# Cross-attention stage: a small scratch column and an added one-column GpSimd operation in the score-clipping loop

A Trainium2 kernel in raw Bass, reviewed for correctness before it was run.

## The reference

~~~python
import numpy as np
import jax
import jax.numpy as jnp
def _softmax(x, axis=-1):
    return jax.nn.softmax(x, axis=axis)
def _gelu(x):
    return jax.nn.gelu(x, approximate=True)
def _silu(x):
    return jax.nn.silu(x)
def _sigmoid(x):
    return jax.nn.sigmoid(x)
def _layernorm(x, axis=-1, eps=1e-05):
    m = jnp.mean(x, axis=axis, keepdims=True)
    v = jnp.var(x, axis=axis, keepdims=True)
    return (x - m) / jnp.sqrt(v + eps)
def _scatter_add(tgt, idx, src, axis=0):
    return tgt.at[idx].add(src)
def _segment_sum(src, seg, n):
    return jax.ops.segment_sum(src, seg, n)
kernel_name = 'mk_decoder_postln_d1_seqx_r4_039735'
def setup_inputs(seed: int=0):
    np.random.seed(seed)
    _w = jnp.asarray
    def _rec_inputs():
        import jax
        import jax.numpy as jnp
        _rk = jax.random.key(seed)
        x = -0.0005207 + 1.001 * jax.random.normal(jax.random.fold_in(_rk, 1), (8, 512, 256), jnp.float32)
        _lenS = 512 - jax.random.randint(jax.random.fold_in(_rk, 7), (8,), 0, max(1, 512 // 4) + 1, jnp.int32)
        _lenS2 = 1024 - jax.random.randint(jax.random.fold_in(_rk, 8), (8,), 0, max(1, 1024 // 4) + 1, jnp.int32)
        _ctx_1024P = jax.random.normal(jax.random.fold_in(_rk, 11), (8, 16, 256), jnp.float32)
        _ctx_1024c = jax.random.dirichlet(jax.random.fold_in(_rk, 511), 0.3 * jnp.ones((16,), jnp.float32), (8, 1024))
        _ctx_1024t = jnp.einsum('bsk,bkd->bsd', _ctx_1024c, _ctx_1024P)
        _ctx_1024t = _ctx_1024t * jax.lax.rsqrt(jnp.mean(jnp.square(_ctx_1024t)) + 1e-12) * 0.953939
        ctx_1024 = -1.52775e-05 + 0.999936 * (_ctx_1024t + 0.3 * jax.random.normal(jax.random.fold_in(_rk, 611), (8, 1024, 256), jnp.float32))
        return (x, ctx_1024)
    x, ctx_1024 = _rec_inputs()
    def _L0_attn_setup():
        import jax, jax.numpy as jnp
        import numpy as np
        S, B, D = (512, 2, 256)
        H, HD = (16, 64)
        SCALE = 1.0 / HD ** 0.5
        key = jax.random.key(seed)
        ks = jax.random.split(key, 7)
        std = 1.0 / np.sqrt(D)
        return {'inputs': jax.random.normal(ks[0], (S, B, D), dtype=jnp.float32), 'Wkv': jax.random.uniform(ks[1], (D, 2 * H * HD), jnp.float32, -std, std), 'bkv': jax.random.uniform(ks[2], (2 * H * HD,), jnp.float32, -std, std), 'Wq': jax.random.uniform(ks[3], (D, H * HD), jnp.float32, -std, std), 'bq': jax.random.uniform(ks[4], (H * HD,), jnp.float32, -std, std), 'Wp': jax.random.uniform(ks[5], (H * HD, D), jnp.float32, -std, std), 'bp': jax.random.uniform(ks[6], (D,), jnp.float32, -std, std)}
    _L0_attn_all = _L0_attn_setup()
    _L0_attn_in = {k: v for k, v in _L0_attn_all.items() if k in ('Wkv', 'bkv', 'Wq', 'bq', 'Wp', 'bp')}
    del _L0_attn_all
    def _L0_xattn_setup():
        import jax, jax.numpy as jnp
        import numpy as np
        DIM = 256
        HEADS = 16
        DHEAD = 64
        INNER = HEADS * DHEAD
        EPS = 1e-05
        def layer_norm(x, g, b):
            mu = jnp.mean(x, axis=-1, keepdims=True)
            var = jnp.mean(jnp.square(x - mu), axis=-1, keepdims=True)
            return (x - mu) * jax.lax.rsqrt(var + EPS) * g + b
        def apply_rope(x, cos, sin):
            d2 = x.shape[-1] // 2
            x1, x2 = (x[..., :d2], x[..., d2:])
            return jnp.concatenate([x1 * cos - x2 * sin, x2 * cos + x1 * sin], axis=-1)
        key = jax.random.key(seed)
        ks = jax.random.split(key, 10)
        B, N, S = (8, 64, 1024)
        latents = jax.random.normal(ks[0], (B, N, DIM), dtype=jnp.float32)
        context = jax.random.normal(ks[1], (B, S, DIM), dtype=jnp.float32)
        cos = jax.random.uniform(ks[2], (S, DHEAD // 2), dtype=jnp.float32)
        sin = jax.random.uniform(ks[3], (S, DHEAD // 2), dtype=jnp.float32)
        init = lambda k, shp, fan_in: jax.random.normal(k, shp, dtype=jnp.float32) / np.sqrt(fan_in)
        return {'latents': latents, 'context': context, 'cos': cos, 'sin': sin, 'ln_lat_g': jnp.ones((DIM,), jnp.float32), 'ln_lat_b': jnp.zeros((DIM,), jnp.float32), 'ln_ctx_g': jnp.ones((DIM,), jnp.float32), 'ln_ctx_b': jnp.zeros((DIM,), jnp.float32), 'Wq': init(ks[4], (DIM, INNER), DIM), 'Wkv': init(ks[5], (DIM, 2 * INNER), DIM), 'Wo': init(ks[6], (INNER, DIM), INNER), 'bo': jnp.zeros((DIM,), jnp.float32)}
    _L0_xattn_all = _L0_xattn_setup()
    _L0_xattn_in = {k: v for k, v in _L0_xattn_all.items() if k in ('cos', 'sin', 'ln_lat_g', 'ln_lat_b', 'ln_ctx_g', 'ln_ctx_b', 'Wq', 'Wkv', 'Wo', 'bo')}
    del _L0_xattn_all
    def _L0_ffn_setup():
        import jax, jax.numpy as jnp
        import numpy as np
        B, S, D = (2, 512, 256)
        H = 512
        E = 8
        K = 2
        HS = 512 * 1
        SCALE = 1.0 / float(np.sqrt(D))
        key = jax.random.key(seed)
        ks = jax.random.split(key, 9)
        init = 0.02
        return {'x': jax.random.normal(ks[0], (B, S, D), dtype=jnp.float32), 'Wr': jax.random.normal(ks[1], (D, E), dtype=jnp.float32) * init, 'rb': jnp.zeros((E,), dtype=jnp.float32), 'W1': jax.random.normal(ks[2], (E, D, H), dtype=jnp.float32) * init, 'W2': jax.random.normal(ks[3], (E, H, D), dtype=jnp.float32) * init, 'W3': jax.random.normal(ks[4], (E, D, H), dtype=jnp.float32) * init, 'Ws1': jax.random.normal(ks[5], (D, HS), dtype=jnp.float32) * init, 'Ws2': jax.random.normal(ks[6], (HS, D), dtype=jnp.float32) * init, 'Ws3': jax.random.normal(ks[7], (D, HS), dtype=jnp.float32) * init}
    _L0_ffn_all = _L0_ffn_setup()
    _L0_ffn_in = {k: v for k, v in _L0_ffn_all.items() if k in ('Wr', 'rb', 'W1', 'W2', 'W3', 'Ws1', 'Ws2', 'Ws3')}
    del _L0_ffn_all
    return {'x': x, 'ctx_1024': ctx_1024, 'L0_attn_Wkv': _L0_attn_in['Wkv'], 'L0_attn_bkv': _L0_attn_in['bkv'], 'L0_attn_Wq': _L0_attn_in['Wq'], 'L0_attn_bq': _L0_attn_in['bq'], 'L0_attn_Wp': _L0_attn_in['Wp'], 'L0_attn_bp': _L0_attn_in['bp'], 'L0_xattn_cos': _L0_xattn_in['cos'], 'L0_xattn_sin': _L0_xattn_in['sin'], 'L0_xattn_ln_lat_g': _L0_xattn_in['ln_lat_g'], 'L0_xattn_ln_lat_b': _L0_xattn_in['ln_lat_b'], 'L0_xattn_ln_ctx_g': _L0_xattn_in['ln_ctx_g'], 'L0_xattn_ln_ctx_b': _L0_xattn_in['ln_ctx_b'], 'L0_xattn_Wq': _L0_xattn_in['Wq'], 'L0_xattn_Wkv': _L0_xattn_in['Wkv'], 'L0_xattn_Wo': _L0_xattn_in['Wo'], 'L0_xattn_bo': _L0_xattn_in['bo'], 'L0_ffn_Wr': _L0_ffn_in['Wr'], 'L0_ffn_rb': _L0_ffn_in['rb'], 'L0_ffn_W1': _L0_ffn_in['W1'], 'L0_ffn_W2': _L0_ffn_in['W2'], 'L0_ffn_W3': _L0_ffn_in['W3'], 'L0_ffn_Ws1': _L0_ffn_in['Ws1'], 'L0_ffn_Ws2': _L0_ffn_in['Ws2'], 'L0_ffn_Ws3': _L0_ffn_in['Ws3']}
def reference(x, ctx_1024, L0_attn_Wkv, L0_attn_bkv, L0_attn_Wq, L0_attn_bq, L0_attn_Wp, L0_attn_bp, L0_xattn_cos, L0_xattn_sin, L0_xattn_ln_lat_g, L0_xattn_ln_lat_b, L0_xattn_ln_ctx_g, L0_xattn_ln_ctx_b, L0_xattn_Wq, L0_xattn_Wkv, L0_xattn_Wo, L0_xattn_bo, L0_ffn_Wr, L0_ffn_rb, L0_ffn_W1, L0_ffn_W2, L0_ffn_W3, L0_ffn_Ws1, L0_ffn_Ws2, L0_ffn_Ws3):
    import jax
    import jax.numpy as jnp
    def _L0_attn_ref(inputs, Wkv, bkv, Wq, bq, Wp, bp):
        import jax, jax.numpy as jnp
        import numpy as np
        S, B, D = (512, 2, 256)
        H, HD = (16, 64)
        SCALE = 1.0 / HD ** 0.5
        s, b, _ = inputs.shape
        kv = inputs @ Wkv + bkv
        k, v = jnp.split(kv, 2, axis=-1)
        q = inputs @ Wq + bq
        k = k.reshape(s, b, H, HD)
        q = q.reshape(s, b, H, HD)
        v = v.reshape(s, b, H, HD)
        attn = jnp.einsum('sbhd,tbhd->bhst', q, k) * SCALE
        attn = jax.nn.softmax(attn, axis=-1)
        attn_vec = jnp.einsum('bhst,tbhd->sbhd', attn, v)
        attn_vec = attn_vec.reshape(s, b, H * HD)
        return attn_vec @ Wp + bp
    def _L0_xattn_ref(latents, context, cos, sin, ln_lat_g, ln_lat_b, ln_ctx_g, ln_ctx_b, Wq, Wkv, Wo, bo):
        import jax, jax.numpy as jnp
        import numpy as np
        DIM = 256
        HEADS = 16
        DHEAD = 64
        INNER = HEADS * DHEAD
        EPS = 1e-05
        def layer_norm(x, g, b):
            mu = jnp.mean(x, axis=-1, keepdims=True)
            var = jnp.mean(jnp.square(x - mu), axis=-1, keepdims=True)
            return (x - mu) * jax.lax.rsqrt(var + EPS) * g + b
        def apply_rope(x, cos, sin):
            d2 = x.shape[-1] // 2
            x1, x2 = (x[..., :d2], x[..., d2:])
            return jnp.concatenate([x1 * cos - x2 * sin, x2 * cos + x1 * sin], axis=-1)
        b, n, _ = latents.shape
        s = context.shape[1]
        lat = layer_norm(latents, ln_lat_g, ln_lat_b)
        ctx = layer_norm(context, ln_ctx_g, ln_ctx_b)
        q = (lat @ Wq).reshape(b, n, HEADS, DHEAD).transpose(0, 2, 1, 3)
        kv = ctx @ Wkv
        k, v = jnp.split(kv, 2, axis=-1)
        k = k.reshape(b, s, HEADS, DHEAD).transpose(0, 2, 1, 3)
        v = v.reshape(b, s, HEADS, DHEAD).transpose(0, 2, 1, 3)
        k = apply_rope(k, cos[None, None], sin[None, None])
        scale = DHEAD ** (-0.5)
        attn = jnp.einsum('bhnd,bhsd->bhns', q, k) * scale
        attn = jnp.clip(attn, -11.0, 11.0)
        attn = jax.nn.softmax(attn, axis=-1)
        out = jnp.einsum('bhns,bhsd->bhnd', attn, v)
        out = out.transpose(0, 2, 1, 3).reshape(b, n, INNER)
        return out @ Wo + bo
    def _L0_ffn_ref(x, Wr, rb, W1, W2, W3, Ws1, Ws2, Ws3):
        import jax, jax.numpy as jnp
        import numpy as np
        B, S, D = (2, 512, 256)
        H = 512
        E = 8
        K = 2
        HS = 512 * 1
        SCALE = 1.0 / float(np.sqrt(D))
        logits = jnp.einsum('bsd,de->bse', x, Wr) * SCALE
        _, idx = jax.lax.top_k(logits + rb, K)
        gathered = jnp.take_along_axis(logits, idx, axis=-1)
        w = jax.nn.softmax(gathered, axis=-1)
        w_full = jnp.sum(jax.nn.one_hot(idx, E, dtype=x.dtype) * w[..., None], axis=-2)
        h = jnp.einsum('bsd,edh->bseh', x, W1) * jax.nn.silu(jnp.einsum('bsd,edh->bseh', x, W3))
        expert_out = jnp.einsum('bseh,ehd->bsed', h, W2)
        out = jnp.einsum('bsed,bse->bsd', expert_out, w_full)
        hs = jnp.einsum('bsd,dh->bsh', x, Ws1) * jax.nn.silu(jnp.einsum('bsd,dh->bsh', x, Ws3))
        out = out + jnp.einsum('bsh,hd->bsd', hs, Ws2)
        return out
    x = _layernorm(x + _L0_attn_ref(x, L0_attn_Wkv, L0_attn_bkv, L0_attn_Wq, L0_attn_bq, L0_attn_Wp, L0_attn_bp), axis=-1)
    x = _layernorm(x + _L0_xattn_ref(x, ctx_1024, L0_xattn_cos, L0_xattn_sin, L0_xattn_ln_lat_g, L0_xattn_ln_lat_b, L0_xattn_ln_ctx_g, L0_xattn_ln_ctx_b, L0_xattn_Wq, L0_xattn_Wkv, L0_xattn_Wo, L0_xattn_bo), axis=-1)
    x = _layernorm(x + _L0_ffn_ref(x, L0_ffn_Wr, L0_ffn_rb, L0_ffn_W1, L0_ffn_W2, L0_ffn_W3, L0_ffn_Ws1, L0_ffn_Ws2, L0_ffn_Ws3), axis=-1)
    return x
_drawn_inputs = setup_inputs
def setup_inputs(seed=0):
    import zlib
    import numpy as np
    out = dict(_drawn_inputs(seed))
    spreads = {'L0_xattn_ln_lat_g': (1.0, 0.6),
     'L0_xattn_ln_lat_b': (0.0, 0.65),
     'L0_xattn_ln_ctx_g': (1.0, 0.2),
     'L0_xattn_ln_ctx_b': (0.0, 0.1),
     'L0_xattn_bo': (0.0, 0.1),
     'L0_ffn_rb': (0.0, 0.417)}
    factors = {'L0_attn_bq': 8.0,
     'L0_xattn_cos': 5.764,
     'L0_xattn_sin': 5.726,
     'L0_ffn_Wr': 7.468,
     'L0_ffn_W1': 3.363,
     'L0_ffn_W2': 3.362,
     'L0_ffn_W3': 3.397,
     'L0_ffn_Ws1': 3.009,
     'L0_ffn_Ws2': 2.985,
     'L0_ffn_Ws3': 3.021}
    for name, (base, spread) in spreads.items():
        noise = np.random.default_rng([zlib.crc32(name.encode()), seed]).standard_normal(out[name].shape)
        drawn = base * np.exp(spread * noise) if base else spread * noise
        out[name] = jnp.asarray(drawn.astype(out[name].dtype))
    for name, factor in factors.items():
        out[name] = (out[name] * factor).astype(out[name].dtype)
    return out
~~~

## The kernel before

This version passed the check below.

Parts that the change does not touch are left out, as marked.

~~~python
import math
from contextlib import ExitStack
import concourse.bass as bass
from concourse import mybir
P = 128
F32 = mybir.dt.float32
F32R = mybir.dt.float32r
BF16 = mybir.dt.bfloat16
U32 = mybir.dt.uint32
ALU = mybir.AluOpType
ACT = mybir.ActivationFunctionType
AX = mybir.AxisListType
EPS = 1e-5
S, B, D = 8, 512, 256
H, HD = 16, 64
INNER = H * HD
CTX = 1024
SCALE = float(HD) ** -0.5
CLIP = 11.0
E, FF = 8, 512
KD = D // P
PAIRS = H // 2
ROUTED = (2 * S * B + E * 511) // 512 * 512
# ... lines 24 to 51 left out
class Weights:
    def __init__(self, nc, ctx, name, raw, loaded, parts):
        self.raw, self.loaded, self.parts = raw, loaded, parts
        self.hi_done = ctx.enter_context(nc.semaphore(f"{name}_hi_done"))
        self.lo_done = ctx.enter_context(nc.semaphore(f"{name}_lo_done"))
# ... lines 57 to 65 left out
def self_attention(nc, x, Wkv, bkv, Wq, bq, Wp, bp, x1_dram, ident, identb, raw, loaded, load_next):
    CH, TT, BI = 8, 4, 16
    BIG = 1e30
    with ExitStack() as ctx:
        def sb(name, shape, dt=F32):
            return ctx.enter_context(nc.sbuf_tensor(name, shape, dt))
        def sem(name):
            return ctx.enter_context(nc.semaphore(name))
# ... lines 74 to 84 left out
        bp_sb = sb("a_bp", [P, D])
        mhalf = sb("a_mhalf", [P, TT])
        xt = sb("a_xt", [P, 2, TT, D])
        xT = [sb(f"a_xT_{n}", [P, KD, TT * P], F32R) for n in "hl"]
        QT = sb("a_QT", [P, PAIRS, TT * P])
        KB = sb("a_KB", [P, PAIRS, TT, 2 * P])
        V = sb("a_V", [P, TT, INNER])
# ... lines 92 to 95 left out
        PT = sb("a_PT", [P, H, P])
        OT = [sb(f"a_OT_{n}", [P, PAIRS, P], F32R) for n in "hl"]
# ... lines 98 to 103 left out
        ps = ctx.enter_context(nc.psum_tensor("a_ps", [P, 8, 512], F32))
        EARLY = 5
        S_PARTS = 4
# ... lines 107 to 141 left out
        with nc.Block() as block:
# ... lines 143 to 178 left out
            def _(pool):
                pool.memset(KB[:, :, :, :], 0.0).then_inc(consts, 1)
                pool.memset(mneg[:, :], -BIG).then_inc(consts, 1)
                pool.memset(same16[:, :], 0.0).then_inc(consts, 1)
                pool.memset(mhalf[:, :], -0.5).then_inc(consts, 1)
                pool.wait_ge(consts, 4)
                k = 4
# ... lines 186 to 198 left out
                with pool.Fori(0, CH // 2) as i:
                    for half in range(2):
                        c = 2 * i + half
                        wait_filled(pool, ("x", 1), c)
                        for t in range(TT):
                            pool.tensor_tensor(xt[:, half, t], xt[:, half, t], bp_sb[:, :], ALU.add
                                               ).then_inc(biased, 1)
                        for t in range(TT):
# ... lines 207 to 214 left out
                            if t:
                                pool.wait_ge(var_ready, c * TT + t)
                                pool.tensor_tensor(rs[:, :], ve[:, :], mhalf[:, 0:1], ALU.pow).then_inc(rstd_ready, 1)
                        pool.wait_ge(var_ready, c * TT + TT)
                        pool.tensor_tensor(rs[:, :], ve[:, :], mhalf[:, 0:1], ALU.pow).then_inc(rstd_ready, 1)
            def fill(key, mm):
                mm.then_inc(filled[slots.slot(key)], 1)
# ... lines 222 to 365 left out
            def _(dve):
                LINKS = 5 * TT
# ... lines 368 to 374 left out
                def keys(c, n):
                    wait_filled(dve, ("proj", n), c)
                    for hh in range(2):
                        ins = dve.tensor_scalar(
                            KB[hh * HD:(hh + 1) * HD, n, :, hh * P:(hh + 1) * P],
                            bank(("proj", n))[hh * HD:(hh + 1) * HD].rearrange("p (t n) -> p t n", t=TT),
                            bk_sb[hh * HD:(hh + 1) * HD, n:n + 1], None, ALU.add)
                    ins.then_inc(drained[slots.slot(("proj", n))], 1)
                weights.split_lo(dve, 0)
# ... lines 384 to 395 left out
                with dve.Fori(0, CH // 2) as i:
                    for half in range(2):
# ... lines 398 to 403 left out
                        def values(ns):
                            for n in ns:
                                wait_filled(dve, ("proj", n), c)
                                t, h2 = (n - 16) // 2, (n - 16) % 2
                                dve.tensor_tensor(V[:, t, h2 * 512:(h2 + 1) * 512], bank(("proj", n)),
                                                  bv_sb[:, h2 * 512:(h2 + 1) * 512], ALU.add
                                                  ).then_inc(drained[slots.slot(("proj", n))], 1)
                        def compact_scores(t, parts=range(4)):
# ... lines 412 to 425 left out
                        def normalise(t):
                            dve.wait_ge(exped, c * TT + t + 1)
                            link(dve.tensor_reduce(den[:, :], Sc[:, t % 2], AX.X, ALU.add))
                            link(dve.reciprocal(den[:, :], den[:, :]))
                            dve.tensor_tensor(Sc[:, t % 2], Sc[:, t % 2], den[:, :].unsqueeze(2).broadcast_to([P, H, S]),
# ... lines 431 to 440 left out
                        def residual(t):
                            wait_filled(dve, ("y", t), c)
                            dve.wait_ge(biased, c * TT + t + 1)
                            ins = dve.tensor_tensor(y[:, t % 2], bank(("y", t))[:, 0:D], xt[:, half, t], ALU.add)
                            slot = slots.slot(("y", t))
                            ins.then_inc(drained[slot], 1)
                            dve.wait_ge(drained[slot], slots.drained(("y", t), c))
                            link(dve.bn_stats(st[:, :], y[:, t % 2]))
                            dve.sem_inc(stats_taken, 1)
                            link(dve.bn_aggr(mv[:, :], st[:, :]))
                            dve.tensor_scalar(ve[:, :], mv[:, 1:2], EPS, None, ALU.add).then_inc(var_ready, 1)
                        def norm(t):
                            dve.wait_ge(rstd_ready, c * TT + t + 1)
                            if t == 0:
                                dve.wait_ge(stored[half], i * (16 * S))
                            dve.tensor_scalar(x1t[:, half, t], y[:, t % 2], mv[:, 0:1], rs[:, :], ALU.subtract,
                                              ALU.mult).then_inc(x1_ready, 1)
                        for n in range(EARLY, 8):
                            keys(c, n)
                        for t in range(2):
                            compact_scores(t)
                            values([16 + 4 * t])
                            normalise(t)
                            values(range(17 + 4 * t, 20 + 4 * t))
                        for t in range(TT):
                            if t:
                                residual(t - 1)
                            if t + 2 < TT:
                                compact_scores(t + 2, (0, 1))
                            elif t == 2:
                                x_lo(c + 1)
                            else:
                                keys(c + 1, 2)
                            lo_of_o(t)
                            if t:
                                norm(t - 1)
                            if t + 2 < TT:
                                compact_scores(t + 2, (2, 3))
                                normalise(t + 2)
                            else:
                                for n in ((0, 1) if t == 2 else range(3, EARLY)):
                                    keys(c + 1, n)
                        residual(TT - 1)
                        norm(TT - 1)
                        assert made[0] == LINKS
def cross_attention(nc, x1_dram, context, cos, sin, lg, lb, cg, cb, bo, x2_dram, ident, identr, raw, loaded):
    NT, CT = B // P, CTX // P
    HG, PG = H // 2, PAIRS // 2
    LO, HI = math.exp(-CLIP), math.exp(CLIP)
    with ExitStack() as ctx:
        def sb(name, shape, dt=F32):
            return ctx.enter_context(nc.sbuf_tensor(name, shape, dt))
        def sem(name):
            return ctx.enter_context(nc.semaphore(name))
        wq = [sb(f"b_wq_{n}", [P, KD * INNER], F32R) for n in "hl"]
        wk = [sb(f"b_wk_{n}", [P, KD * INNER], F32R) for n in "hl"]
        wv = [sb(f"b_wv_{n}", [P, KD * INNER], F32R) for n in "hl"]
        wo = [sb(f"b_wo_{n}", [P, PAIRS * D], F32R) for n in "hl"]
        weights = Weights(nc, ctx, "b_w", raw, loaded, (wk, wv, wq, wo))
        cos_sb = sb("b_cos", [P, CT, HD // 2])
        sin_sb = sb("b_sin", [P, CT, 2, HD // 2])
        ones = sb("b_ones", [P, HD])
        gam = sb("b_gam", [P, 2, KD])
        bet = sb("b_bet", [P, 2, KD])
        bo_sb = sb("b_bo", [P, D])
        mhalf = sb("b_mhalf", [P, CT + NT])
        rows = sb("b_rows", [P, CT + NT, D])
        x1 = sb("b_x1", [P, NT, D])
        cT = [sb(f"b_cT_{n}", [P, KD, CTX], F32R) for n in "hl"]
        lT = [sb(f"b_lT_{n}", [P, KD, B], F32R) for n in "hl"]
        KT = sb("b_KT", [P, HG, CTX], F32R)
        V = raw[:, 2:4, :].rearrange("p a n -> p (a n)").rearrange("p (t n) -> p t n", t=CT)
        QQ = sb("b_QQ", [P, 2, 2, 2, B], F32R)
        OT = [sb(f"b_OT_{n}", [P, PG, B], F32R) for n in "hl"]
        probs = raw[:, 0:2, :].rearrange("p a n -> p (a n)").rearrange("p (s n) -> p s n", s=4)
        def at_step(j, hh):
            return 2 * ((j + 1) % 2) + hh
        krot = probs[:, 0, :].rearrange("p (a n) -> p a n", a=2)
        kswap = probs[:, 1, 0:HG * HD]
        knat = QQ[:, 1].rearrange("p a b n -> p (a b n)").rearrange("p (t n) -> p t n", t=2)
        acc = sb("b_acc", [P, 2, 2, B])
        r = sb("b_r", [P, B])
        o = sb("b_o", [P, B])
        zc = sb("b_zc", [P, 512])
        zl = [probs[:, 3, 0:B], probs[:, 3, B:2 * B]]
        st = sb("b_st", [P, CT + NT, 6])
        mv = sb("b_mv", [P, CT + NT, 2])
        ve = sb("b_ve", [P, CT + NT])
        rs = sb("b_rs", [P, CT + NT])
        ps = ctx.enter_context(nc.psum_tensor("b_ps", [P, 8, 512], F32))
        Q0_AT = 5
        def cx_step(p):
            return 3 if p + 1 < PG else 1
        banks = {"A": 0, "B": 2, 4: 4, 5: 5, 6: 6, 7: 7}
        order = []
        for g in range(2):
            for t in range(CT):
                order.append((("kv", g, t), "BA"[t % 2] if t <= Q0_AT else "AB"[t % 2]))
                if g == 0 and t < KD:
                    order.append((("lx", t), 6 + t))
                if t == Q0_AT:
                    order.append((("q", g, 0), "B"))
                if t >= 2:
                    order += [(("kt", g, t - 2, a), 4 + 2 * (t % 2) + a) for a in range(2)]
            order += [(("s", g, 0, 0, hh), "AB"[hh]) for hh in range(2)]
            order += [(("kt", g, CT - 2, a), 4 + a) for a in range(2)]
            for p in range(PG):
                for j in range(4):
                    if (p, j) != (PG - 1, 3):
                        pn, jn = (p, j + 1) if j < 3 else (p + 1, 0)
                        order += [(("s", g, pn, jn, hh), "AB"[hh]) for hh in range(2)]
                    if (p, j) == (0, 0):
                        order += [(("kt", g, CT - 1, a), 6 + a) for a in range(2)]
                    if j == 0:
                        if p:
                            order.append((("sum", g, p - 1), 6))
                        if p + 1 < PG:
                            order.append((("q", g, p + 1), 7 if p else 5))
                        order.append((("o", g, p), 4 + p % 2))
                    if g == 1 and j == cx_step(p):
                        order.append((("cx", p), 7))
            order += [(("sum", g, PG - 1), 6), (("y", g, 0), 7), (("y", g, 1), 4)]
        slots = Slots(order, {"A": 2, "B": 2}, ("o", "cx"))
        filled = {s: sem(f"b_filled{s}") for s in banks}
        drained = {s: sem(f"b_drained{s}") for s in banks}
        consts = sem("b_consts")
        consts_in = sem("b_consts_in")
        ctx_in = sem("b_ctx_in")
        lat_in = sem("b_lat_in")
        x1_in = sem("b_x1_in")
        cx_turned = sem("b_cx_turned")
        q_ready = sem("b_q_ready")
# ... lines 573 to 613 left out
        ZB = 2 * KD
        ZN = ZB + KD
        ROWS = CT + NT
        NCONST = 4
        with nc.Block() as block:
# ... lines 619 to 621 left out
                sp.dma_start(rows[:, CT:ROWS, :], x1_dram[0].rearrange("(t p) d -> p t d", p=P)).then_inc(lat_in, 16)
                for half in (0, 1):
                    sp.dma_start(sin_sb[:, :, half, :], sin.rearrange("(t p) n -> p t n", p=P)).then_inc(consts_in, 16)
                sp.dma_start(cos_sb[:, :, :], cos.rearrange("(t p) n -> p t n", p=P)).then_inc(consts_in, 16)
                for n, (g_in, b_in) in enumerate(((cg, cb), (lg, lb))):
                    sp.dma_start(gam[:, n, :], g_in.rearrange("(k p) -> p k", p=P), allow_slow_non_contiguous=True
                                 ).then_inc(consts_in, 16)
                    sp.dma_start(bet[:, n, :], b_in.rearrange("(k p) -> p k", p=P), allow_slow_non_contiguous=True
                                 ).then_inc(consts_in, 16)
                sp.dma_start(bo_sb[:, :], bo.partition_broadcast(P)).then_inc(consts_in, 16)
                def load(what, b):
                    dst, src, done = {"context": (rows[:, 0:CT, :], context, ctx_in),
                                      "latents": (rows[:, CT:ROWS, :], x1_dram, lat_in),
                                      "residual": (x1[:, :, :], x1_dram, x1_in)}[what]
                    sp.dma_start(dst, src[bass.ds(b, 1)].rearrange("a (t p) d -> p (a t) d", p=P)).then_inc(done, 16)
                def spread(b, g, p):
                    n = g * PG + p
                    sp.wait_ge(qh_ready, b * (2 * PG) + n + 1)
                    for hh in range(2):
                        here, there = slice(hh * HD, (hh + 1) * HD), slice((1 - hh) * HD, (2 - hh) * HD)
                        sp.dma_start(QQ[there, n % 2, hh, 0, :].bitcast(F32), QQ[here, n % 2, hh, 0, :].bitcast(F32)
                                     ).then_inc(q_spread, 16)
                with sp.Fori(0, S) as b:
                    sp.wait_ge(z_ready, ZB + b * ZN)
                    load("context", (b + 1) % S)
                    sp.wait_ge(stored, b * 16)
                    load("residual", b)
                    sp.wait_ge(z_ready, ZB + b * ZN + KD)
                    load("latents", (b + 1) % S)
                    for g in range(2):
                        for p in range(PG):
                            spread(b, g, p)
                    sp.wait_ge(out_ready, (b + 1) * NT)
                    sp.dma_start(x2_dram[bass.ds(b, 1)].rearrange("a (t p) d -> p (a t) d", p=P), x1[:, :, :]
                                 ).then_inc(stored, 16)
                sp.wait_ge(stored, 16 * S)
            @block.gpsimd
            def _(pool):
                pool.memset(ones[:, :], 1.0).then_inc(consts, 1)
                pool.memset(mhalf[:, :], -0.5).then_inc(consts, 1)
                pool.wait_ge(consts, 2)
                pool.wait_ge(var_ready, 1)
                pool.tensor_tensor(rs[:, :], ve[:, :], mhalf[:, :], ALU.pow).then_inc(rstd_ready, 1)
                pool.wait_ge(consts_in, 16 * 8)
                pool.tensor_scalar(sin_sb[:, :, 0, :], sin_sb[:, :, 0, :], -1.0, None, ALU.mult).then_inc(consts, 1)
                pool.wait_ge(consts, 3)
                pool.sem_inc(consts, 1)
                with pool.Fori(0, S) as b:
                    for g in range(2):
                        for t in range(CT):
                            pool.wait_ge(kh_ready, b * (2 * CT) + (g * CT + t + 1))
                            nat = knat[:, t % 2, :].rearrange("p (q x n) -> p q x n", x=4, n=HD)
                            pool.tensor_tensor(nat[:, :, 1:3, :],
                                               krot[:, t % 2, :].rearrange("p (q a n) -> p q a n", a=2, n=HD),
                                               nat[:, :, 0::3, :].bitcast(F32), ALU.subtract).then_inc(knat_ready, 1)
                        if g == 0:
                            pool.wait_ge(x1_in, (b + 1) * 16)
                            pool.tensor_tensor(x1[:, :, :], x1[:, :, :],
                                               bo_sb[:, :].unsqueeze(1).broadcast_to([P, NT, D]), ALU.add
                                               ).then_inc(biased, 1)
                        for p in range(PG):
                            for j in range(4):
                                for hh in range(2):
                                    pr = probs[:, at_step(j, hh), :]
                                    wait_drained(pool, ("s", g, p, j, hh), b)
                                    pool.tensor_scalar(pr, pr, HI, LO, ALU.min, ALU.max).then_inc(clipped, 1)
                                if (g, p, j) == (1, 0, 0):
                                    pool.wait_ge(var_ready, 2 * b + 2)
                                    pool.tensor_tensor(rs[:, :], ve[:, :], mhalf[:, :], ALU.pow).then_inc(rstd_ready, 1)
                    pool.wait_ge(var_ready, 2 * b + 3)
                    pool.tensor_tensor(rs[:, 0:NT], ve[:, 0:NT], mhalf[:, 0:NT], ALU.pow).then_inc(rstd_ready, 1)
            def scores(pe, b, g, p, j):
                n = g * PG + p
                for hh in range(2):
                    key = ("s", g, p, j, hh)
                    wait_free(pe, key, b)
                    if j == 0 and hh == 0:
                        pe.wait_ge(q_spread, b * (32 * 2 * PG) + 32 * (n + 1))
                        pe.wait_ge(q_ready, b * (2 * PG) + n + 1)
                    if p == 0:
                        for a in range(2):
                            wait_drained(pe, ("kt", g, 2 * j + 1, a), b)
                            wait_drained(pe, ("kt", g, 2 * j, a), b)
                    for a in range(2):
                        t = 2 * j + a
                        pe.matmul(bank(key, a), KT[:, 2 * p + hh, t * P:(t + 1) * P], QQ[:, n % 2, hh, 0, :],
                                  start=True, stop=False)
                for a in range(2):
                    for hh in range(2):
                        t, own = 2 * j + a, slice(hh * HD, (hh + 1) * HD)
                        mm = pe.matmul(bank(("s", g, p, j, hh), a), KT[own, 2 * p + hh, t * P:(t + 1) * P],
                                       QQ[own, n % 2, hh, 1, :], start=False, stop=True)
                        if a == 1:
                            fill(("s", g, p, j, hh), mm)
            def queries(pe, b, g, p):
                key = ("q", g, p)
                wait_free(pe, key, b)
                col = (g * PG + p) * P
                terms = [u for k in range(KD) for u in three_terms(
                    wq[0][:, k * INNER + col:k * INNER + col + P], wq[1][:, k * INNER + col:k * INNER + col + P],
                    lT[0][:, k, :], lT[1][:, k, :])]
                for a, (lhsT, rhs) in enumerate(terms):
                    mm = pe.matmul(bank(key), lhsT, rhs, start=(a == 0), stop=(a == len(terms) - 1))
                fill(key, mm)
            def sums(pe, b, g, p):
                key = ("sum", g, p)
                wait_free(pe, key, b)
                pe.wait_ge(acc_ready, b * (16 * PG) + (step(g, p, 3) + 1) * 2)
                for hh in range(2):
                    mm = pe.matmul(bank(key)[hh * HD:(hh + 1) * HD, :], ones[:, :], acc[:, p % 2, hh, :],
                                   start=True, stop=True)
                fill(key, mm)
            def keys_values(pe, b, g, t):
                key = ("kv", g, t)
                wait_free(pe, key, b)
                if g == 0 and t in (0, CT // 2):
                    pe.wait_ge(zl_ready, b * ZN + (ZB if t else KD))
                for a, w in enumerate((wk, wv)):
                    n = 0
                    for k in range(KD):
                        c0 = k * INNER + g * HG * HD
                        for lhsT, rhs in three_terms(cT[0][:, k, t * P:(t + 1) * P], cT[1][:, k, t * P:(t + 1) * P],
                                                     w[0][:, c0:c0 + HG * HD], w[1][:, c0:c0 + HG * HD]):
                            mm = pe.matmul(bank(key, a), lhsT, rhs, start=(n == 0), stop=(n == 3 * KD - 1))
                            n += 1
                fill(key, mm)
            def context_turn(pe, c, dst, before):
                k, t0 = block_rows(c)
                pe.wait_ge(normed, before + t0 + 4)
                for a in range(4):
                    mm = pe.transpose(dst[:, a * P:(a + 1) * P], rows[:, t0 + a, k * P:(k + 1) * P], ident[:, :])
# ... lines 753 to 930 left out
            def _(dve):
                LINKS = 2 * CT + 2
# ... lines 933 to 939 left out
                def variances(b, taken):
# ... lines 941 to 944 left out
                    link(ins, b)
                    dve.tensor_scalar(ve[:, :], mv[:, :, 1], EPS, None, ALU.add).then_inc(var_ready, 1)
                def normalise(t, dst, src, done):
                    dve.tensor_scalar(dst, src, mv[:, t, 0:1], rs[:, t:t + 1], ALU.subtract, ALU.mult).then_inc(done, 1)
# ... lines 949 to 959 left out
                def k_sin(b, g, t, at):
# ... lines 961 to 966 left out
                    dve.sem_inc(drained[slots.slot(key)], 1)
                    dve.tensor_tensor(krot[:, t % 2, :], krot[:, t % 2, :], kswap, ALU.add).then_inc(rotated, 1)
                weights.split_lo(dve, 0)
                for t in range(ROWS):
# ... lines 971 to 987 left out
                TAKEN = ROWS + 1 + NT + 1
                FIRST = ROWS + 1
                with dve.Fori(0, S) as b:
# ... lines 991 to 994 left out
                    for g in range(2):
# ... lines 996 to 1031 left out
                        for p in range(PG):
                            for j in range(4):
                                for hh in range(2):
# ... lines 1035 to 1039 left out
                                    if j == 0:
                                        dve.tensor_tensor(total, pr[:, 0:B], pr[:, B:2 * B], ALU.add).then_inc(acc_ready, 1)
                                    else:
                                        if hh == 0:
                                            dve.wait_ge(acc_ready, b * (16 * PG) + step(g, p, j) * 2)
                                        dve.tensor_tensor(total, total, pr[:, 0:B], ALU.add).then_inc(pchain, 1)
                                    if j and hh == 1:
                                        for h2 in range(2):
                                            e, total = probs[:, at_step(j, h2), :], acc[:, p % 2, h2, :]
                                            dve.wait_ge(pchain, b * (12 * PG) + ((g * PG + p) * 3 + j - 1) * 2 + h2 + 1)
                                            dve.tensor_tensor(total, total, e[:, B:2 * B], ALU.add).then_inc(acc_ready, 1)
                                    if 0 < p < PG - 1 and at == (3, 0):
                                        o_scaled(p - 1)
# ... lines 1053 to 1087 left out
                        for a in range(2):
# ... lines 1089 to 1092 left out
                            xs = x1[:, 2 * a:2 * a + 2, :].rearrange("p t n -> p (t n)")
                            drain(key, dve.tensor_tensor(xs, bank(key), xs, ALU.add))
                    for a in range(2):
                        wait_drained(dve, ("y", 1, a), b)
# ... lines 1097 to 1102 left out
                    link(ins, b)
                    dve.tensor_scalar(ve[:, 0:NT], mv[:, 0:NT, 1], EPS, None, ALU.add).then_inc(var_ready, 1)
                    context_lo(PG - 1)
                    dve.wait_ge(rstd_ready, 2 * b + 3)
# ... lines 1107 to 1109 left out
def experts(nc, x2_dram, Wr, rb, W1, W2, W3, Ws1, Ws2, Ws3, out, ident, xs, xs_clear):
    TOK = S * B
    NT, CH, CT = TOK // P, TOK // 512, 4
    HB = FF // P
    RSCALE = 1.0 / math.sqrt(D)
    TILES = ROUTED // 512
    EARLY = 5
    UNITS = CH + TILES
    FIRST, LATE = EARLY, EARLY + TILES
    RING = 8
    with ExitStack() as ctx:
        def sb(name, shape, dt=F32):
            return ctx.enter_context(nc.sbuf_tensor(name, shape, dt))
        def sem(name):
            return ctx.enter_context(nc.semaphore(name))
        ys = nc.dram_tensor("c_ys", (TILES * 512, D), F32, kind="Internal").ap()
# ... lines 1126 to 1178 left out
        posu = sb("c_posu", [P, 2, NT], U32)
        mhalf = sb("c_mhalf", [P, CT])
        st = sb("c_st", [P, CT, 6])
        mv = sb("c_mv", [P, CT, 2])
# ... lines 1183 to 1185 left out
        ps = ctx.enter_context(nc.psum_tensor("c_ps", [P, 8, 512], F32))
# ... lines 1187 to 1228 left out
        SETS = TILES + 2
# ... lines 1230 to 1237 left out
        HALF = CH * KD // 2
# ... lines 1239 to 1242 left out
        with nc.Block() as block:
# ... lines 1244 to 1293 left out
            def _(pool):
                pool.iota(topi[:, 0, :], pattern=[[1, E]], base=0, channel_multiplier=0).then_inc(consts, 1)
                pool.iota(lane_u[:, :], pattern=[[1, TILES]], base=0, channel_multiplier=0).then_inc(consts, 1)
                pool.memset(mhalf[:, :], -0.5).then_inc(consts, 1)
                pool.memset(every[:, :], 1.0).then_inc(consts, 1)
                pool.memset(carry[:, :, :], 1.0).then_inc(consts, 1)
# ... lines 1300 to 1341 left out
                def root(c):
                    pool.wait_ge(var_ready, c + 1)
                    if c >= 2:
                        pool.wait_ge(out_ready, (c - 1) * CT)
                    pool.tensor_tensor(rs[:, c % 2, :], ve[:, :], mhalf[:, :], ALU.pow).then_inc(rstd_ready, 1)
                for t in range(NT):
                    slot = t % RING
# ... lines 1349 to 1488 left out
            def _(dve):
# ... lines 1490 to 1498 left out
                def rank():
                    dve.wait_ge(consts, 11)
                    dve.wait_ge(consts_in, 32)
                    dve.wait_ge(logits_read, 1)
                    link(dve.tensor_tensor(logit[:, :, :], lg2[:, :, 0, :], lg2[:, :, 1, :], ALU.add))
                    link(dve.tensor_tensor(biased[:, :, :], logit[:, :, :],
                                           rb_sb[:, :].unsqueeze(1).broadcast_to([P, NT, E]), ALU.add))
                    for t in range(NT):
                        ins = dve.max(top[:, t, :], biased[:, t, :])
# ... lines 1508 to 1515 left out
                    link(ins)
                    dve.tensor_tensor(mark[:, :, :].rearrange("p e t -> p t e"), hot[:, 0], hot[:, 1], ALU.add
                                      ).then_inc(marked, 1)
                def places():
                    dve.wait_ge(ranked, 1)
                    link(dve.tensor_tensor_scan(upto[:, :, :].rearrange("p e t -> p (e t)"),
                                                carry[:, :, :].rearrange("p e t -> p (e t)"),
                                                ps[:, 7, NT * E:2 * NT * E], 0.0, ALU.mult, ALU.add))
                    link(dve.tensor_tensor(counts[:, :, :], upto[:, :, NT - 1].unsqueeze(2).broadcast_to([P, E, 8]),
                                           steps[:, :].unsqueeze(1).broadcast_to([P, E, 8]), ALU.is_gt))
                    link(dve.tensor_reduce(tiles[:, :], counts[:, :, :], AX.X, ALU.add))
                    link(dve.tensor_tensor_scan(ends[:, :], every_f[:, :], tiles[:, :], 0.0, ALU.mult, ALU.add))
                    link(dve.tensor_tensor(tiles[:, :], ends[:, :], tiles[:, :], ALU.subtract))
                    link(dve.scalar_tensor_tensor(upto[:, :, :], tiles[:, :].unsqueeze(2).broadcast_to([P, E, NT]), 512.0,
                                                  upto[:, :, :], ALU.mult, ALU.add))
                    link(dve.tensor_tensor(upto[:, :, :].rearrange("p e t -> p (e t)"),
                                           upto[:, :, :].rearrange("p e t -> p (e t)"), ps[:, 7, 0:NT * E], ALU.subtract))
                    for a in range(2):
                        link(dve.tensor_tensor(prod[:, :, :], hot[:, a], upto[:, :, :].rearrange("p e t -> p t e"), ALU.mult))
                        link(dve.tensor_reduce(posf[:, a, :], prod[:, :, :], AX.X, ALU.add))
                    dve.tensor_copy(posu[:, :, :], posf[:, :, :]).then_inc(places_ready, 1)
                def owners():
                    link(dve.tensor_tensor(passed[:, :, :], ends[:, :].unsqueeze(1).broadcast_to([P, TILES, E]),
                                           lane_j[:, :].unsqueeze(2).broadcast_to([P, TILES, E]), ALU.is_le))
                    link(dve.tensor_reduce(owner[:, :], passed[:, :, :], AX.X, ALU.add))
                    dve.tensor_scalar(owner_u[:, :], owner[:, :], float(E - 1), None, ALU.min).then_inc(owners_ready, 1)
                def shares(part):
                    if part == 0:
                        for a in range(2):
                            link(dve.tensor_tensor(prod[:, :, :], hot[:, a], logit[:, :, :], ALU.mult))
                            link(dve.tensor_reduce(pick[:, a, :], prod[:, :, :], AX.X, ALU.add))
                        link(dve.tensor_tensor(pmax[:, :], pick[:, 0, :], pick[:, 1, :], ALU.max))
                        dve.tensor_tensor(pick[:, :, :], pick[:, :, :], pmax[:, :].unsqueeze(1).broadcast_to([P, 2, NT]),
                                          ALU.subtract).then_inc(route_in, 1)
                    if part == 1:
                        dve.wait_ge(route_exp, 1)
                        link(dve.tensor_tensor(pmax[:, :], pick[:, 0, :], pick[:, 1, :], ALU.add))
                        link(dve.reciprocal(pmax[:, :], pmax[:, :]))
                        link(dve.tensor_tensor(pick[:, :, :], pick[:, :, :],
# ... lines 1555 to 1565 left out
                def take(u, half):
# ... lines 1567 to 1575 left out
                    else:
                        t = chunk_of(u) * CT + 2 * half
                        at = y[:, t:t + 2, :].rearrange("p t d -> p (t d)")
                        ins = dve.tensor_tensor(at, src, at, ALU.add)
                    ins.then_inc(y_drained[half], 1)
                def add_dense(c):
                    dve.wait_ge(scattered, 16 * 2 * NT)
                    at = y[:, c * CT:(c + 1) * CT, :]
                    return chained(dve.tensor_tensor(at, at, dense[c], ALU.add))
                def combine(c):
                    if c < EARLY:
# ... lines 1587 to 1590 left out
                    for a in range(2):
                        for t in range(c * CT, (c + 1) * CT):
# ... lines 1593 to 1595 left out
                            ins = dve.scalar_tensor_tensor(y[:, t, :], took[slot // 2][:, 2 * (slot % 2) + a, :],
                                                           pick[:, a, t:t + 1], y[:, t, :], ALU.mult, ALU.add)
                            if a == 1:
                                ins.then_inc(took_read, 1)
# ... lines 1600 to 1608 left out
                    if c:
                        dve.wait_ge(rstd_ready, c)
                    dve.tensor_scalar(ve[:, :], mv[:, :, 1], EPS, None, ALU.add).then_inc(var_ready, 1)
                    dve.wait_ge(rstd_ready, c + 1)
                    if c >= 2:
# ... lines 1614 to 1656 left out
def build(nc, x, ctx_1024, aWkv, abkv, aWq, abq, aWp, abp, cos, sin, lg, lb, cg, cb, xWq, xWkv, xWo, xbo,
          Wr, rb, W1, W2, W3, Ws1, Ws2, Ws3, out, upto="abc", x1_out=None, x2_out=None):
    x1_dram = x1_out if x1_out is not None else nc.dram_tensor("x1", (S, B, D), F32, kind="Internal").ap()
    with ExitStack() as ctx:
        ident = ctx.enter_context(nc.sbuf_tensor("ident", [P, P], F32))
        identr = ctx.enter_context(nc.sbuf_tensor("identr", [P, P], F32R))
        identb = ctx.enter_context(nc.sbuf_tensor("identb", [P, P], BF16))
        zeros = ctx.enter_context(nc.sbuf_tensor("zeros", [P, D], F32))
        made = ctx.enter_context(nc.semaphore("ident_made"))
        xs = nc.dram_tensor("xs", (ROUTED, D), F32, kind="Internal").ap()
        xs_clear = ctx.enter_context(nc.semaphore("xs_clear"))
# ... lines 1668 to 1683 left out
        x2_dram = x2_out if x2_out is not None else nc.dram_tensor("x2", (S, B, D), F32, kind="Internal").ap()
        with ExitStack() as attention:
            raw = attention.enter_context(nc.sbuf_tensor("raw", [P, 4, 2048], F32))
            loaded = [[attention.enter_context(nc.semaphore(f"{name}_w_loaded{n}")) for n in range(4)] for name in "ab"]
# ... lines 1688 to 1702 left out
_INS = ['x', 'ctx_1024', 'L0_attn_Wkv', 'L0_attn_bkv', 'L0_attn_Wq', 'L0_attn_bq', 'L0_attn_Wp', 'L0_attn_bp',
# ... lines 1704 to 1706 left out
_OUTS = [((S, B, D), 'float32')]
def kernel(**inputs):
# ... lines 1709 to 1714 left out
    for name in _INS:
        a = _np.ascontiguousarray(inputs[name])
        arrays[f"in_{name}_dram"] = a
        args.append(nc.dram_tensor(f"in_{name}_dram", a.shape, _mybir.dt.from_np(a.dtype), kind="ExternalInput").ap())
    for i, (shape, dtype) in enumerate(_OUTS):
        dt = _mybir.dt.from_np(_np.dtype(dtype))
        args.append(nc.dram_tensor(f"out_{i}_dram", shape, dt, kind="ExternalOutput").ap())
# ... lines 1722 to 1725 left out
~~~

## The change

The clipping loop on GpSimd gains a one-column add between the wait for a drained score block and the clip of that block. It puts a short, fixed pause ahead of the large in-place `tensor_scalar`. The add reads the constant column `mhalf[:, 0:1]` twice and writes a scratch column of its own, `beat`. The mathematics, the semaphores and the buffers of the stage stay as they were.

~~~diff
--- before.py
+++ after.py
@@ -503,8 +503,9 @@
         gam = sb("b_gam", [P, 2, KD])
         bet = sb("b_bet", [P, 2, KD])
         bo_sb = sb("b_bo", [P, D])
         mhalf = sb("b_mhalf", [P, CT + NT])
+        beat = sb("b_beat", [P, 1])
         rows = sb("b_rows", [P, CT + NT, D])
         x1 = sb("b_x1", [P, NT, D])
         cT = [sb(f"b_cT_{n}", [P, KD, CTX], F32R) for n in "hl"]
         lT = [sb(f"b_lT_{n}", [P, KD, B], F32R) for n in "hl"]
@@ -683,8 +684,9 @@
                             for j in range(4):
                                 for hh in range(2):
                                     pr = probs[:, at_step(j, hh), :]
                                     wait_drained(pool, ("s", g, p, j, hh), b)
+                                    pool.tensor_tensor(beat[:, :], mhalf[:, 0:1], mhalf[:, 0:1], ALU.add)
                                     pool.tensor_scalar(pr, pr, HI, LO, ALU.min, ALU.max).then_inc(clipped, 1)
                                 if (g, p, j) == (1, 0, 0):
                                     pool.wait_ge(var_ready, 2 * b + 2)
                                     pool.tensor_tensor(rs[:, :], ve[:, :], mhalf[:, :], ALU.pow).then_inc(rstd_ready, 1)
~~~

## The check

The check is the build for the chip, then a run in the instruction-level simulator with its race detector on. The run must end, and the outputs must be finite and agree with the reference within bounds. The ways it can end:

A. it passes
B. a data race: two accesses to the same memory (SBUF, PSUM or DRAM) that nothing orders, a PSUM bank conflict among them
C. a semaphore race: a wait that different increments can meet, or an increment or clear that is not ordered with a wait and can change what the wait sees
D. deadlock or hang: instructions wait on each other for ever, whether the build finds the cycle, the simulator stops, or the run times out
E. NaN or inf turns up in an output or on the way
F. wrong values: finite, but they differ from the reference by more than the check allows
G. a read of memory that was never written or still holds another tile's data, or an access out of bounds
H. the build refuses the kernel: no space, an operand or instruction that the hardware rules do not allow, or a check of the builder such as low-precision accumulation
I. the chip stops the program with an error

## The review, before the run

**What is new.** There is one SBUF tensor, `beat = sb("b_beat", [P, 1])`, and one Pool instruction in the clip loop. It runs 2·4·4·2 = 64 times per batch trip and 512 times over `pool.Fori(0, S)`. It carries no `then_inc`.

**Inputs.** `mhalf` is written once, by `pool.memset(mhalf[:, :], -0.5).then_inc(consts, 1)`. Pool passes `pool.wait_ge(consts, 2)` before any reader runs. Nothing else shown writes `mhalf`, so the read is initialised and ordered. Both inputs are the same column, and two reads do not conflict.

**The output `beat`.** No engine reads it, so there is no read-after-write and no stale value can spread. The only conflict is each beat against the next one.
- Beats of different steps may also be joined through `clipped`, the reuse of the `probs` ring and a later `drained`.
- The beats for `hh=0` and `hh=1` of one step are not joined that way. The second waits on its own score slot, which need not depend on the first clip.
- That pair is therefore ordered by Pool's program order alone, with the clip between them.

The Trainium skill's "GPSIMD Engine Reference" says consecutive Pool instructions are no barrier between Q7 cores, and that each core owns sixteen fixed partitions. Its hazard is a read of partitions that a different core wrote. Here each core writes only its own partitions of `beat`, in program order, and nobody reads them. This is write-after-write on one in-order engine, and every write stores -1.0. It would fail only if the detector demands a semaphore between two writes of the same engine. No line shown settles that, because the older Pool rewrites of `rs` are all joined through `var_ready` and `rstd_ready`.

**The clip after the beat.** `wait_drained(pool, ("s", g, p, j, hh), b)` still stands before both instructions. Pool's queue is in order, so the wait moving ahead of the beat still holds back `tensor_scalar(pr, pr, HI, LO, ...)`. The clip touches `probs` and the beat touches `mhalf` and `beat`. These are separate allocations, so the two do not conflict.

**Semaphores.** `clipped` is still incremented once per clip, 64 per trip, by the clip itself. The beat increments nothing, so no count and no wait target moves. `rstd_ready`, `knat_ready` and `biased` are untouched.

**Deadlock.** The beat waits on nothing new, and Pool only reaches each clip a little later. No edge is added to the wait graph.

**Legality.** Pool already runs `tensor_tensor` on F32 SBUF operands, and the first stage passes `mhalf[:, 0:1]` as an operand. Both inputs and the output are `[P, 1]`, start at partition 0, and involve no PSUM. `ALU.add` on Pool is already used for `x1` plus `bo_sb`.

**Space.** Per partition, the weights take 65,536 bytes and the other cross-attention tensors about 125,744. `raw` and the identities and zeros take about 35,072. The sum is near 226,352 bytes.
- The Trainium skill's "SBUF — State Buffer" gives 224 KiB active, which is 229,376 bytes, so about 3,000 remain before any descriptor scratch.
- That is more than the skill's usual 208 KiB usable, so the hidden build code must reserve less than the usual scratch.
- The new column needs 4 bytes, or a few tens with padding. It could fail only if the earlier version had almost nothing left.

**Numerics.** -0.5 + -0.5 = -1.0, finite and unused. Clip bounds, exponentials and sums are unchanged.

**Least trusted place.** The unsynchronised rewrite of `beat` within one step. SBUF headroom comes next.

Chances: A 75%, B 17%, C 1%, D 1%, E 0.5%, F 1%, G 0.5%, H 3.5%, I 0.5%.

Forecast: A

## The result

The version failed with a data race.

~~~text
RaceCondition: Single-core race (core 0)
WRITE(b_beat) without proper synchronization with prior op WRITE(b_beat) which is Pool instruction #155, but this WRITE is only synchronized with Pool instructions through #151.
Prior Instruction I-2768 :  PL TensorTensor wait:S[b_drainedA]>=R[Pool_tmp_2765] out=[dt.float32@b_beat_set:[[1, 128], [1, 1]]] in=[dt.float32@b_mhalf_set:[[12, 128], [1, 1]], dt.float32@b_mhalf_set:[[12, 128], [1, 1]]] op=AluOpType.add 
Current Instruction I-2775 :  PL TensorTensor wait:S[b_drainedB]>=R[Pool_tmp_2772] out=[dt.float32@b_beat_set:[[1, 128], [1, 1]]] in=[dt.float32@b_mhalf_set:[[12, 128], [1, 1]], dt.float32@b_mhalf_set:[[12, 128], [1, 1]]] op=AluOpType.add 
~~~

## The repair

A later version passed the same check. Against the failing version:

~~~diff
--- before.py
+++ after.py
@@ -498,19 +498,19 @@
         wo = [sb(f"b_wo_{n}", [P, PAIRS * D], F32R) for n in "hl"]
         weights = Weights(nc, ctx, "b_w", raw, loaded, (wk, wv, wq, wo))
         cos_sb = sb("b_cos", [P, CT, HD // 2])
         sin_sb = sb("b_sin", [P, CT, 2, HD // 2])
         ones = sb("b_ones", [P, HD])
         gam = sb("b_gam", [P, 2, KD])
         bet = sb("b_bet", [P, 2, KD])
         bo_sb = sb("b_bo", [P, D])
         mhalf = sb("b_mhalf", [P, CT + NT])
-        beat = sb("b_beat", [P, 1])
+        beat = sb("b_beat", [P, 16 * PG])
         rows = sb("b_rows", [P, CT + NT, D])
         x1 = sb("b_x1", [P, NT, D])
         cT = [sb(f"b_cT_{n}", [P, KD, CTX], F32R) for n in "hl"]
         lT = [sb(f"b_lT_{n}", [P, KD, B], F32R) for n in "hl"]
         KT = sb("b_KT", [P, HG, CTX], F32R)
         V = raw[:, 2:4, :].rearrange("p a n -> p (a n)").rearrange("p (t n) -> p t n", t=CT)
         QQ = sb("b_QQ", [P, 2, 2, 2, B], F32R)
         OT = [sb(f"b_OT_{n}", [P, PG, B], F32R) for n in "hl"]
         probs = raw[:, 0:2, :].rearrange("p a n -> p (a n)").rearrange("p (s n) -> p s n", s=4)
@@ -679,19 +679,19 @@
                             pool.wait_ge(x1_in, (b + 1) * 16)
                             pool.tensor_tensor(x1[:, :, :], x1[:, :, :],
                                                bo_sb[:, :].unsqueeze(1).broadcast_to([P, NT, D]), ALU.add
                                                ).then_inc(biased, 1)
                         for p in range(PG):
                             for j in range(4):
                                 for hh in range(2):
                                     pr = probs[:, at_step(j, hh), :]
                                     wait_drained(pool, ("s", g, p, j, hh), b)
-                                    pool.tensor_tensor(beat[:, :], mhalf[:, 0:1], mhalf[:, 0:1], ALU.add)
+                                    pool.tensor_tensor(beat[:, step(g, p, j) * 2 + hh:step(g, p, j) * 2 + hh + 1], mhalf[:, 0:1], mhalf[:, 0:1], ALU.add)
                                     pool.tensor_scalar(pr, pr, HI, LO, ALU.min, ALU.max).then_inc(clipped, 1)
                                 if (g, p, j) == (1, 0, 0):
                                     pool.wait_ge(var_ready, 2 * b + 2)
                                     pool.tensor_tensor(rs[:, :], ve[:, :], mhalf[:, :], ALU.pow).then_inc(rstd_ready, 1)
                     pool.wait_ge(var_ready, 2 * b + 3)
                     pool.tensor_tensor(rs[:, 0:NT], ve[:, 0:NT], mhalf[:, 0:NT], ALU.pow).then_inc(rstd_ready, 1)
             def scores(pe, b, g, p, j):
                 n = g * PG + p
                 for hh in range(2):
~~~

## Which parts matter

Each of these was run through the same check:

- only the part of the repair at lines 507 to 507 (from `beat = sb("b_beat", [P, 1])`) of the failing version: was refused by the build ("AssertionError: tensor_tensor free size mismatch: AP[0] has 64 elements per partition, AP[1] has 1 elements per partition /   line 1724, in kernel: build(nc, *args) /   line 1701, in build: cross_attention(nc, x1_dram, ctx_1024, cos, sin, lg, lb, cg, cb, xbo, x2_dram, ident, identr, raw,")
- only the part of the repair at lines 688 to 688 (from `pool.tensor_tensor(beat[:, :], mhalf[:, 0:1], mhalf[:, 0:1], ALU.add)`) of the failing version: was refused by the build ("IndexError: slice (Some(1), Some(2), None) for dimension 1 is out of range [0, 1] for [128, 1] /   line 1724, in kernel: build(nc, *args) /   line 1701, in build: cross_attention(nc, x1_dram, ctx_1024, cos, sin, lg, lb, cg, cb, xbo, x2_dram, ident, identr, raw,")

## Why

**The fault.** Two lines cause it: `beat = sb("b_beat", [P, 1])` and `pool.tensor_tensor(beat[:, :], mhalf[:, 0:1], mhalf[:, 0:1], ALU.add)`. Every trip of the clip loop writes the same 128 × 1 fp32 elements. The write carries no `then_inc`, so no wait counts it directly.

The message names two writes of `b_beat` on Pool. The prior one waits on `b_drainedA`, the current one on `b_drainedB`. By `(("s", g, pn, jn, hh), "AB"[hh])`, A is `hh` 0 and B is `hh` 1. Both the instruction names (I-2768, I-2775) and the wait registers (2765, 2772) are 7 apart, so these are most likely the two neighbouring beats of one step.

The order on Pool within a step is as follows.
1. It waits for the drain of A, writes `beat`, and clips A with `.then_inc(clipped, 1)`.
2. It waits for the drain of B and writes `beat` again.

Between the two writes Pool meets only the wait on B's drain. B's score block is computed and drained without needing A's clip, so that wait brings back knowledge of older Pool work only: "only synchronized with Pool instructions through #151", while the prior write is #155. The detector does not take Pool's program order as an order between the two writes.

The numbers fit the first step of a `g == 0` half, if only engine instructions are counted. There #155 is the beat for `hh` 0, #154 the `biased` add, and #153, #152 and #151 the key subtractions for t = 7, 6 and 5. The list `order` places the `kt` entries of t = 5 before the first `s` entries, and those of 6 and 7 after them. PE would then have waited for `knat_ready` through t = 5. This is a fit and not proof, since part of PE's code is left out.

**The repair.** `beat` becomes `[P, 16 * PG]`. With `PG` = 4 that is 64 columns, one for each of the 2·4·4·2 beats of a trip over `b`. The write goes to column `step(g, p, j) * 2 + hh`. `step` is left out, but `acc_ready` uses it at two counts a step and `16 * PG` a trip, which matches 64 different columns.

Neighbouring beats now share no bytes, so there is nothing to order within a trip. A column is written again only in the next trip, after many waits that join Pool with the other engines. The passing run shows that this is enough.

This removes the overlap within a trip; it does not add an order. Between trips the overlap remains, and the waits already there had to cover it.

**The parts.** Neither line stands alone.
- The wider tensor with the old write was refused with "tensor_tensor free size mismatch".
- The new index with the old tensor was refused with "IndexError: slice (Some(1), Some(2), None)", which is the second beat's column.

Both refusals come at the build, so they show only that the lines need each other. The diff has no other lines.

**Not settled.** The evidence does not show whether fewer columns would do, or whether a semaphore wait between beats would also pass (not run).

## On a chip

Probably no harm: both writes store -1.0 to a column that nobody reads. The Trainium skill's "GPSIMD Engine Reference" has each Q7 core work on its own sixteen partitions and start an instruction after finishing its share of the one before, so no two cores would write the same bytes. This rests on that page and the code; no chip run is shown.

## The review in hindsight

The review found what is most likely the reported pair and named it as the least trusted place, but chose A and gave B 17%. The step that went wrong is "This is write-after-write on one in-order engine, and every write stores -1.0." That argues about harm on hardware, while the check asks whether something orders the two accesses.

It then said "It would fail only if the detector demands a semaphore between two writes of the same engine. No line shown settles that" and treated the open question as mostly closed. It leaned on program order counting.

No line settles the write-after-write case outright, but the code leans one way. Pool waits on its own increments from the two memsets with `pool.wait_ge(consts, 2)` before it reads `mhalf`. DVE waits on its own `pchain` between adds into one accumulator. Every other Pool engine instruction printed in that loop carries a `then_inc`, and the beat is the only one without. The review had itself seen that the `rs` rewrites were all joined through semaphores, which is a weak hint, since DVE reads `rs` and needs those waits in any case.

The rest holds: the initialised inputs, the unchanged counts, and the build's acceptance of the operands and the space.

## What to carry to other kernels

When a change adds a scratch output that nobody reads, still list its writers: the race detector reported two writes of the same bytes by one engine, in program order and with the same value. Ask which semaphore wait between the two writes carries knowledge of the first one. If there is none, one course is to give each write its own bytes until a wait that joins them comes round, as the passing repair did. Equal values and a missing reader bear on harm on a chip; they did not keep the race detector from failing this version.
